# Half-width float32r matmuls, a reordered steady-state loop for the feed-forward and attention products, and constants spread over more SBUF pools

A Trainium2 kernel in Tile, reviewed for correctness before it was run.

## The reference

~~~python
import numpy as np
import jax
import jax.numpy as jnp
def _softmax(x, axis=-1):
    return jax.nn.softmax(x, axis=axis)
def _gelu(x):
    return jax.nn.gelu(x, approximate=True)
def _silu(x):
    return jax.nn.silu(x)
def _sigmoid(x):
    return jax.nn.sigmoid(x)
def _layernorm(x, axis=-1, eps=1e-05):
    m = jnp.mean(x, axis=axis, keepdims=True)
    v = jnp.var(x, axis=axis, keepdims=True)
    return (x - m) / jnp.sqrt(v + eps)
def _scatter_add(tgt, idx, src, axis=0):
    return tgt.at[idx].add(src)
def _segment_sum(src, seg, n):
    return jax.ops.segment_sum(src, seg, n)
kernel_name = 'mk_seq_postln_d1_jaxref_r4_24f4e8'
def setup_inputs(seed: int=0):
    np.random.seed(seed)
    _w = jnp.asarray
    def _L0_attn_setup():
        import jax, jax.numpy as jnp
        import numpy as np
        CHUNK = 32
        key = jax.random.key(seed)
        ks = jax.random.split(key, 7)
        B, T, D = (4, 2048, 256)
        s = 1.0 / np.sqrt(D)
        return {'x': jax.random.normal(ks[0], (B, T, D), jnp.float32), 'W_q': jax.random.normal(ks[1], (D, D), jnp.float32) * s, 'W_k': jax.random.normal(ks[2], (D, D), jnp.float32) * s, 'W_v': jax.random.normal(ks[3], (D, D), jnp.float32) * s, 'W_g': jax.random.normal(ks[4], (D, D), jnp.float32) * s, 'W_o': jax.random.normal(ks[5], (D, D), jnp.float32) * s, 'log_decay': jax.random.normal(ks[6], (D,), jnp.float32) * 0.1}
    _L0_attn_in = _L0_attn_setup()
    def _L0_ffn_setup():
        import jax, jax.numpy as jnp
        import numpy as np
        DIM = 256
        HIDDEN = 768
        SCALE = 1.0 / 127.0
        def _dequant(w_int, dtype):
            return w_int.astype(dtype) * jnp.asarray(SCALE, dtype)
        key = jax.random.key(seed)
        k_x, k_g, k_u, k_d = jax.random.split(key, 4)
        x = jax.random.normal(k_x, (4, 512, DIM), dtype=jnp.float32)
        w_gate = jax.random.randint(k_g, (HIDDEN, DIM), -127, 128, dtype=jnp.int32)
        w_up = jax.random.randint(k_u, (HIDDEN, DIM), -127, 128, dtype=jnp.int32)
        w_down = jax.random.randint(k_d, (DIM, HIDDEN), -127, 128, dtype=jnp.int32)
        return {'x': x, 'w_gate': w_gate, 'w_up': w_up, 'w_down': w_down}
    _L0_ffn_in = _L0_ffn_setup()
    _d = {'L0_attn_x': _L0_attn_in['x'], 'L0_attn_W_q': _L0_attn_in['W_q'], 'L0_attn_W_k': _L0_attn_in['W_k'], 'L0_attn_W_v': _L0_attn_in['W_v'], 'L0_attn_W_g': _L0_attn_in['W_g'], 'L0_attn_W_o': _L0_attn_in['W_o'], 'L0_attn_log_decay': _L0_attn_in['log_decay'], 'L0_ffn_w_gate': _L0_ffn_in['w_gate'], 'L0_ffn_w_up': _L0_ffn_in['w_up'], 'L0_ffn_w_down': _L0_ffn_in['w_down']}
    _x0 = _d['L0_attn_x']
    _d['L0_attn_x'] = jax.random.normal(jax.random.fold_in(jax.random.key(seed), 1), (4, 2048, 256), dtype=_x0.dtype)
    del _x0
    return _d
def reference(L0_attn_x, L0_attn_W_q, L0_attn_W_k, L0_attn_W_v, L0_attn_W_g, L0_attn_W_o, L0_attn_log_decay, L0_ffn_w_gate, L0_ffn_w_up, L0_ffn_w_down):
    def _L0_attn_ref(x, W_q, W_k, W_v, W_g, W_o, log_decay):
        import jax, jax.numpy as jnp
        import numpy as np
        CHUNK = 32
        B, T, D = x.shape
        C = CHUNK
        nc = T // C
        Q = x @ W_q.T
        K = x @ W_k.T
        V = x @ W_v.T
        decay = jax.lax.stop_gradient(jax.nn.sigmoid(log_decay[0]))
        pos = jnp.arange(C, dtype=x.dtype)
        diff = pos[:, None] - pos[None, :]
        mask = jnp.where(diff >= 0, decay ** diff, jnp.zeros((), x.dtype))
        Qc = Q.reshape(B, nc, C, D)
        Kc = K.reshape(B, nc, C, D)
        Vc = V.reshape(B, nc, C, D)
        S = jnp.einsum('bncd,bnkd->bnck', Qc, Kc) * mask
        O = jnp.einsum('bnck,bnkd->bncd', S, Vc).reshape(B, T, D)
        gate = jax.nn.sigmoid(x @ W_g.T)
        out = gate * O @ W_o.T + x
        return out
    def _L0_ffn_ref(x, w_gate, w_up, w_down):
        import jax, jax.numpy as jnp
        import numpy as np
        DIM = 256
        HIDDEN = 768
        SCALE = 1.0 / 127.0
        def _dequant(w_int, dtype):
            return w_int.astype(dtype) * jnp.asarray(SCALE, dtype)
        wg = _dequant(w_gate, x.dtype)
        wu = _dequant(w_up, x.dtype)
        wd = _dequant(w_down, x.dtype)
        gate = jnp.einsum('bsd,hd->bsh', x, wg)
        up = jnp.einsum('bsd,hd->bsh', x, wu)
        h = jax.nn.silu(gate) * up
        return jnp.einsum('bsh,dh->bsd', h, wd)
    x = L0_attn_x
    x = _layernorm(x + _L0_attn_ref(x, L0_attn_W_q, L0_attn_W_k, L0_attn_W_v, L0_attn_W_g, L0_attn_W_o, L0_attn_log_decay), axis=-1)
    x = _layernorm(x + _L0_ffn_ref(x, L0_ffn_w_gate, L0_ffn_w_up, L0_ffn_w_down), axis=-1)
    return x
~~~

## The kernel before

This version passed the check below.

Parts that the change does not touch are left out, as marked.

~~~python
from contextlib import ExitStack
import concourse.bass as bass
import concourse.tile as tile
from concourse import mybir
from concourse.masks import make_identity
from concourse._compat import with_exitstack
F32 = mybir.dt.float32
F32R = mybir.dt.float32r
F16 = mybir.dt.float16
I32 = mybir.dt.int32
AF = mybir.ActivationFunctionType
ALU = mybir.AluOpType
P = 128
CHUNK = 32
PAIR = 2 * CHUNK
SQ = 32
TB = 512
NG = TB // P
HB = TB // 2
SCALE = 1.0 / 127.0
EXACT = 128.0
H_UP = 2.0**23
EPS = 1e-5
U_UP = 2.0**4
HALF = 0.5
SHIFT = 2.0**12
TOP = 1.0 - 0.5 / SHIFT
WHOLE = 1.0 + 1.0 / SHIFT
WARM = 512, 256, 128
@with_exitstack
def kernel_body(
    ctx: ExitStack,
    tc: tile.TileContext,
    x: bass.AP,
# ... lines 35 to 45 left out
):
    nc = tc.nc
    NT, D = x.shape
    H = ffn_gT.shape[1]
    KD = D // P
    KH = H // P
    NB = NT // TB
    assert NB > 3
    const = ctx.enter_context(tc.tile_pool(name="const", bufs=1))
    setup = ctx.enter_context(tc.tile_pool(name="setup", bufs=2))
    xin = ctx.enter_context(tc.tile_pool(name="xin", bufs=2))
    work = ctx.enter_context(tc.tile_pool(name="work", bufs=2))
    norm = ctx.enter_context(tc.tile_pool(name="norm", bufs=4))
    moved = ctx.enter_context(tc.tile_pool(name="moved", bufs=1))
    acts = ctx.enter_context(tc.tile_pool(name="acts", bufs=H // P + 3))
    sums = ctx.enter_context(tc.tile_pool(name="sums", bufs=1))
    small = ctx.enter_context(tc.tile_pool(name="small", bufs=8))
    tiny = ctx.enter_context(tc.tile_pool(name="tiny", bufs=1))
    psum = ctx.enter_context(tc.tile_pool(name="psum", bufs=8, space=bass.MemoryType.PSUM))
    def in_turn(ins):
        tc.keep_in_program_order(ins)
    def bank(name):
        return psum.tile([P, TB], F32, tag="ps", name=name)
    def span(b, start):
        return slice(b * TB, (b + 1) * TB) if start is None else bass.ds(start, TB)
    def queue(start):
        return nc.sync if start is None else nc.gpsimd
    def load_xT(b, start=None, pieces=1):
        xt = xin.tile([P, KD, TB], F32, tag="xT", name=f"xT_{b}")
        src = xT[:, span(b, start)].rearrange("(k p) t -> p k t", p=P)
        n = KD // pieces
        for k in range(0, KD, n):
            queue(start).dma_start(xt[:, k : k + n, :], src[:, k : k + n, :])
        return xt
    def load_xn(b, start=None):
        xn = xin.tile([P, NG, D], F32, tag="x", name=f"x_{b}")
        src = x[span(b, start), :].rearrange("(g p) d -> p g d", p=P)
        queue(start).dma_start(xn, src)
        return xn
    def load_w(eng, w, name, pieces=1):
        k, n = w.shape[0] // P, w.shape[1]
        t = const.tile([P, k, n], w.dtype, tag=name, name=name)
        per = k // pieces
        for i in range(0, k, per):
            eng.dma_start(
                t[:, i : i + per, :], w.rearrange("(k p) n -> p k n", p=P)[:, i : i + per, :]
            )
        return t
    n_pieces = sum(w.shape[0] * w.shape[1] // (P * TB) for w in (ffn_gT, ffn_uT, ffn_dT))
    top = const.tile([P, n_pieces], F32, tag="top", name="top")
    decay = tiny.tile([P, 1], F32, tag="decay", name="decay")
    xTs, xns = {}, {}
    wg = load_w(nc.scalar, w_gT, "wg", pieces=KD)
    xTs[0] = load_xT(0, pieces=KD)
    wv = load_w(nc.scalar, w_vT, "wv")
    nc.scalar.dma_start(decay, log_decay[0:1, 0:1].to_broadcast([P, 1]))
    wq = load_w(nc.sync, w_q, "wq")
    wk = load_w(nc.scalar, w_k, "wk")
    xTs[1] = load_xT(1)
    wo = load_w(nc.sync, w_oT, "wo")
    xns[0] = load_xn(0)
    xns[1] = load_xn(1)
    def pieces_of(t, i):
        k, n = t.shape[1], t.shape[2]
        if n > D:
            return t[:, :, i * TB // k : (i + 1) * TB // k]
        return t[:, i * TB // n : (i + 1) * TB // n, :]
    def int_pieces(w):
        src = w.rearrange("(k p) n -> p k n", p=P)
        return [pieces_of(src, i) for i in range(src.shape[1] * src.shape[2] // TB)]
    def load_int(w, name):
        tiles = []
        for i, src in enumerate(int_pieces(w)):
            t = acts.tile(list(src.shape), I32, tag="u_hi", name=f"{name}_int_{i}")
# ... lines 120 to 122 left out
    ffn_int = [
        load_int(w, name) for w, name in ((ffn_gT, "fg"), (ffn_uT, "fu"), (ffn_dT, "fd"))
    ]
    pi = bank("pi")
    for n in WARM:
        nc.tensor.matmul(
            pi[:, :n],
            lhsT=nc.const_aps.tensor(0.0, [P, P]),
            rhs=nc.const_aps.tensor(0.0, [P, n]),
            start=True,
            stop=True,
        )
    ident = const.tile([P, P], F32, tag="ident", name="ident")
    make_identity(nc, ident)
    eps = tiny.tile([P, 1], F32, tag="eps", name="eps")
    nc.vector.memset(eps, EPS)
    half = tiny.tile([P, NG], F32, tag="half", name="half")
    nc.vector.memset(half, -0.5)
    m_sb = const.tile([P, KD, D], F32, tag="m", name="m_sb")
    def make_m():
        pm = bank("pm")
        for ec in range(KD):
            for dc in range(KD):
                in_turn(
                    nc.tensor.matmul(
                        pm[:, ec * D : (ec + 1) * D],
                        lhsT=wq[:, dc, ec * P : (ec + 1) * P],
                        rhs=wk[:, dc, :],
                        start=(dc == 0),
                        stop=(dc == KD - 1),
                    )
                )
        in_turn(nc.scalar.copy(m_sb.rearrange("p k n -> p (k n)"), pm))
    diff = const.tile([P, CHUNK], I32, tag="diff", name="diff")
    for g in range(P // CHUNK):
        nc.gpsimd.iota(
            diff[g * CHUNK : (g + 1) * CHUNK, :],
            pattern=[[1, CHUNK]],
            base=0,
            channel_multiplier=-1,
        )
    chunk_mask = const.tile([P, CHUNK], F32, tag="chunk_mask", name="chunk_mask")
    nc.vector.tensor_scalar(chunk_mask, diff, 0.0, None, ALU.is_ge)
    table = tiny.tile([P, 1], F32, tag="table", name="table")
    in_turn(nc.scalar.activation(table, eps, AF.Sigmoid))
    bits = []
    for i in range(CHUNK.bit_length() - 1):
        bit_int = setup.tile([P, CHUNK], I32, tag="bit_int", name=f"bit_int_{i}")
        in_turn(
            nc.vector.tensor_scalar(
                bit_int, diff, i, 1, ALU.logical_shift_right, ALU.bitwise_and
            )
        )
        bit, factor = (
            setup.tile([P, CHUNK], F32, tag=f"{tag}_{i}", bufs=1, name=f"{tag}_{i}")
# ... lines 178 to 182 left out
    def make_mask():
        in_turn(nc.scalar.activation(decay, decay, AF.Sigmoid))
        power = decay
        for i, (bit, factor) in enumerate(bits):
            in_turn(
                nc.vector.scalar_tensor_tensor(factor, bit, power, factor, ALU.mult, ALU.add)
            )
            in_turn(nc.vector.tensor_tensor(chunk_mask, chunk_mask, factor, ALU.mult))
            if i < len(bits) - 1:
                square = tiny.tile([P, 1], F32, tag=f"power_{i}", name=f"power_{i}")
                in_turn(nc.vector.tensor_tensor(square, power, power, ALU.mult))
                power = square
    sTs = [const.tile([P, NG, PAIR], F32, tag=f"sT_{i}", name=f"sT_{i}") for i in range(2)]
    for sT in sTs:
        nc.gpsimd.memset(sT, 0.0)
    def integers(w, w_int, name):
        k, n = w.shape[0] // P, w.shape[1]
        both = [
            const.tile([P, k, n], dtype, tag=f"{name}_{kind}", name=f"{name}_{kind}")
            for kind, dtype in (("hi", F32R), ("lo", F16))
        ]
        def cast(kind, which=range(len(w_int))):
            for i in which:
                in_turn(nc.scalar.copy(pieces_of(both[kind], i), w_int[i]))
        return both, cast
    def look_up(which):
        pieces = [piece for pieces in ffn_int for piece in pieces]
        for i in which:
            reduced = nc.vector.tensor_reduce(
                top[:, i : i + 1],
                pieces[i].rearrange("p k n -> p (k n)"),
                mybir.AxisListType.X,
                ALU.max,
                apply_absolute_value=True,
            )
            tc.keep_in_program_order(reduced)
    def wide_counter():
        wide = const.tile([P, top.shape[1]], F32, tag="wide", name="wide")
        in_turn(nc.vector.tensor_scalar(wide, top, EXACT, None, ALU.is_gt))
        ones = tiny.tile([P, 1], F32, tag="ones", name="ones")
        nc.vector.memset(ones, 1.0)
        def count_wide():
            pw = bank("pw")[:1, : top.shape[1]]
            in_turn(nc.tensor.matmul(pw, lhsT=ones, rhs=wide, start=True, stop=True))
            count = tiny.tile([1, 1], F32, tag="count", name="count")
            in_turn(nc.vector.tensor_reduce(count, pw, mybir.AxisListType.X, ALU.add))
# ... lines 229 to 236 left out
    def no_moments(name):
        return small.tile([P, NG, 2], F32, tag="mv", name=f"mv_{name}")
    def moments(r, name, groups=range(NG), order=free, mv=None):
        mv = no_moments(name) if mv is None else mv
        for g in groups:
            st = small.tile([P, 6], F32, tag="st", name=f"st_{name}_{g}")
# ... lines 243 to 245 left out
    def root(mv, name, on_r=1.0, groups=range(NG), order=free):
        std = small.tile([P, NG], F32, tag="rstd", name=f"rstd_{name}")
        span = slice(groups[0], groups[-1] + 1)
        order(
            nc.scalar.activation(
# ... lines 251 to 254 left out
    def layer_norm(r, name, on_r=1.0, on_dst=1.0, mv=None):
        mv = moments(r, name) if mv is None else mv
        rstd = root(mv, name, on_r)
        nc.vector.reciprocal(rstd, rstd)
# ... lines 259 to 272 left out
    def scale_and_shift(mv, std, kind, name, eng=nc.gpsimd, order=free):
        on_r, on_dst = kind
        scale, minus, shift = (
            small.tile([P, NG], F32, tag=tag, name=f"{tag}_{name}")
# ... lines 277 to 283 left out
    def iterated_scale_and_shift(mv, kind, name):
        on_r, on_dst = kind
        def column(tag):
            return small.tile([P, NG], F32, tag=tag, bufs=2, name=f"{tag}_{name}")
# ... lines 288 to 298 left out
        )
        nc.gpsimd.tensor_tensor(y, v, half, ALU.pow)
        nc.gpsimd.tensor_scalar(minus, mv[:, :, 0], -1.0, None, ALU.mult)
        times(t, y, y)
# ... lines 303 to 314 left out
                    bias=shift[:, g : g + 1],
                    scale=scale[:, g : g + 1],
                )
            )
    def weight_parts(w, name, tags):
        hi, lo = (
            const.tile([P, KD, D], F32R, tag=tag, name=f"{name}_{kind}")
            for tag, kind in zip(tags, ("hi", "lo"))
        )
        in_turn(nc.scalar.mul(hi, w, TOP))
        in_turn(nc.gpsimd.tensor_tensor(lo, w, hi.bitcast(F32), ALU.subtract))
        w_parts[name] = [hi, lo]
    def weight_up(name):
        lo = w_parts[name][1]
        in_turn(nc.scalar.mul(lo, lo.bitcast(F32), SHIFT))
    def weight_gap(name):
        hi, lo = w_parts[name]
        gap = const.tile([P, KD, D], F32R, tag=name, name=f"{name}_gap")
        in_turn(nc.gpsimd.tensor_tensor(gap, hi.bitcast(F32), lo.bitcast(F32), ALU.subtract))
        w_parts[name].append(gap)
    def pieces_of_tokens(t, name):
        hi, lo, gap = parts = [
            sums.tile([P, KD, TB], F32R, tag=f"{name[0]}_{kind}", name=f"{name}_{kind}")
            for kind in ("hi", "lo", "gap")
        ]
        def high(k):
            in_turn(nc.scalar.mul(hi[:, k, :], t[:, k, :], TOP))
        def low(k):
            whole = hi[:, k, :].bitcast(F32)
            in_turn(nc.gpsimd.tensor_tensor(lo[:, k, :], t[:, k, :], whole, ALU.subtract))
        def difference(k):
            whole = hi[:, k, :].bitcast(F32)
            in_turn(
                nc.vector.scalar_tensor_tensor(
                    gap[:, k, :], whole, -WHOLE, t[:, k, :], ALU.mult, ALU.add
                )
            )
        return parts, high, low, difference
    def token_parts(t, name):
        parts, high, low, difference = pieces_of_tokens(t, name)
        for k in range(KD):
            high(k)
            low(k)
        return parts, lambda: [difference(k) for k in range(KD)]
    def feature_major(a, b):
        def product(i, pb, kind):
            for k in range(KD):
                in_turn(
                    nc.tensor.matmul(
                        pb,
                        lhsT=a[kind][:, k, i * P : (i + 1) * P],
                        rhs=b[kind][:, k, :],
                        start=kind + k == 0,
                        stop=True,
                        skip_group_check=True,
                    )
                )
        return product
    def token_major(a, b):
        per = TB // D
        def product(i, pb, kind):
            for k in range(KD):
                for j in range(per):
                    g = i * per + j
                    in_turn(
                        nc.tensor.matmul(
                            pb[:, j * D : (j + 1) * D],
                            lhsT=b[kind][:, k, g * P : (g + 1) * P],
                            rhs=a[kind][:, k, :],
                            start=kind + k + j == 0,
                            stop=True,
                            skip_group_check=True,
                        )
                    )
        return product
    def three(name, product, finish):
        banks = [bank(f"p{i}_{name}") for i in range(2)]
        for i, pb in enumerate(banks):
            product(i, pb, 0)
            product(i, pb, 1)
            in_turn(nc.scalar.mul(pb, pb, WHOLE))
        def others(hold=False):
            for i, pb in enumerate(banks):
                product(i, pb, 2)
                if not hold:
                    finish(i, pb)
            return lambda: [finish(i, pb) for i, pb in enumerate(banks)]
        return others
    w_parts = {}
    def split_gate(b, x_parts):
        sg = work.tile([P, KD, TB], F32, tag="sg", name=f"sg_{b}")
        def finish(i, pb):
            in_turn(nc.scalar.activation(sg[:, i, :], pb, AF.Tanh, scale=HALF))
        return sg, three(f"g_{b}", feature_major(w_parts["wg"], x_parts), finish)
    def split_y(b, x_parts):
        yT = work.tile([P, KD, TB], F32, tag="yT", name=f"yT_{b}")
        def finish(i, pb):
            in_steady_turn(nc.vector.tensor_copy(yT[:, i, :], pb))
        return yT, three(f"y_{b}", feature_major(w_parts["m"], x_parts), finish)
    def split_v(b, x_parts):
        v = work.tile([P, NG, D], F32, tag="v", name=f"v_{b}")
        per = TB // D
        def finish(i, pb):
            in_turn(nc.scalar.copy(flat(v, slice(i * per, (i + 1) * per)), pb))
        return v, three(f"v_{b}", token_major(w_parts["wv"], x_parts), finish)
    def attn_gate(b):
        xt = xTs[b]
        sg = work.tile([P, KD, TB], F32, tag="sg", name=f"sg_{b}")
# ... lines 423 to 437 left out
    def attn_y(b):
        xt = xTs[b]
        yT = work.tile([P, KD, TB], F32, tag="yT", name=f"yT_{b}")
# ... lines 441 to 453 left out
    def attn_v(b, between=None):
        xt = xTs[b]
        v = work.tile([P, NG, D], F32, tag="v", name=f"v_{b}")
# ... lines 457 to 527 left out
    def attn_values(b, sT, v, sg, by_half=False):
        goT = work.tile([P, KD, TB], F32, tag="goT", bufs=1, name=f"goT_{b}")
# ... lines 530 to 567 left out
    def project_back_late(b, parts, ws, name):
        per = TB // D
        banks = [bank(f"{name}_{b}_{h}") for h in range(NG // per)]
        hi, lo = (list(zip(part, w)) for part, w in zip(parts, ws))
        def product(g, part, w, first=False):
            in_turn(
                nc.tensor.matmul(
# ... lines 575 to 581 left out
            )
        def high(chunks):
            for i in chunks:
                for g in range(NG):
                    product(g, *hi[i], first=i == 0)
        def low():
            for h in range(NG // per):
                for term in lo:
# ... lines 590 to 597 left out
    def attn_residual(b, goT, beside=None):
        xn = xns.pop(b)
        r = norm.tile([P, NG, D], F32, tag="h", name=f"h_{b}")
# ... lines 601 to 622 left out
    def split_out(b, go_parts):
        xn = xns.pop(b)
        r = norm.tile([P, NG, D], F32, tag="h", name=f"h_{b}")
# ... lines 626 to 636 left out
    def transpose_h(b, h, up=H_UP):
        up = H_UP / up
        hi = work.tile([P, KD, TB], F32R, tag="hT_hi", name=f"hT_hi_{b}")
        lo = work.tile([P, KD, TB], F16, tag="hT_lo", name=f"hT_lo_{b}")
        for dc in range(KD):
            pt = bank(f"pt_{b}_{dc}")
            for g in range(NG):
                in_turn(
                    nc.tensor.transpose(
                        pt[:, g * P : (g + 1) * P], h[:, g, dc * P : (dc + 1) * P], ident
                    )
# ... lines 648 to 655 left out
    NQ = P // SQ
    def move_h(b, h):
        sq = moved.tile([P, D // SQ, NG, SQ], F32, tag="sq", name=f"sq_{b}")
# ... lines 659 to 664 left out
        hT = moved.tile([P, KD, NQ, NG * SQ], F32, tag="hT", name=f"hT_{b}")
        for q in range(NQ):
            for j in range(NQ):
                nc.sync.dma_start(
                    hT[j * SQ : (j + 1) * SQ, :, q, :],
                    sq[q * SQ : (q + 1) * SQ, j::NQ, :, :].rearrange(
                        "p k g t -> p k (g t)"
                    ),
                )
        return hT
    def split_h(b, hT):
        hi = work.tile([P, KD, TB], F32R, tag="hT_hi", name=f"hT_hi_{b}")
        lo = work.tile([P, KD, TB], F16, tag="hT_lo", name=f"hT_lo_{b}")
        for dc in range(KD):
            whole = hT[:, dc, :, :].rearrange("p q (g t) -> p g q t", g=NG)
            in_order = [
                part[:, dc, :].rearrange("p (g q t) -> p g q t", g=NG, q=NQ)
                for part in (hi, lo)
            ]
            tc.keep_in_program_order(nc.scalar.copy(in_order[0], whole))
            nc.gpsimd.tensor_tensor(
                in_order[1], whole, in_order[0].bitcast(F32), ALU.subtract
            )
        return hi, lo
    late_splits, lagging = [], False
    def no_more_splits():
        while late_splits:
            late_splits.pop(0)()
    def ffn_up(b, hT, uT, chunks, cols=slice(0, TB), held=False, low_first=False):
        n = cols.stop - cols.start
        for hc in chunks:
            pg = bank(f"fg_{b}_{hc}_{cols.start}")[:, :n]
            pu = bank(f"fu_{b}_{hc}_{cols.start}")[:, :n]
            kinds = (1, 0) if hc % 2 or low_first else (0, 1)
            for kind in kinds:
                for pb, w in ((pg, fg), (pu, fu)):
                    for dc in range(KD):
                        product = nc.tensor.matmul(
                            pb,
                            lhsT=w[kind][:, dc, hc * P : (hc + 1) * P],
                            rhs=hT[kind][:, dc, cols],
                            start=(kind == kinds[0] and dc == 0),
                            stop=(kind == kinds[1] and dc == KD - 1),
                        )
                        in_turn(product)
            s = work.tile([P, n], F32, tag="s", name=f"s_{b}_{hc}")
            in_turn(nc.scalar.activation(s, pg, AF.Silu, scale=SCALE / H_UP))
            no_more_splits()
            if len(uT[0]) == hc:
                for kind, dtype, tiles in zip(("hi", "lo"), (F32R, F16), uT):
                    tiles.append(
                        acts.tile([P, TB], dtype, tag=f"u_{kind}", name=f"u_{kind}_{b}_{hc}")
                    )
            def multiply(hc=hc, pu=pu, s=s):
                u = work.tile([P, n], F32, tag="u", bufs=3, name=f"u_{b}_{hc}")
                in_steady_turn(
                    nc.vector.scalar_tensor_tensor(u, pu, U_UP / H_UP, s, ALU.mult, ALU.mult)
                )
                hi, lo = uT[0][hc][:, cols], uT[1][hc][:, cols]
                def split():
                    in_steady_turn(nc.scalar.copy(hi, u))
                    in_steady_turn(nc.gpsimd.tensor_tensor(lo, u, hi.bitcast(F32), ALU.subtract))
                if lagging:
                    late_splits.append(split)
                else:
                    split()
            if held:
                return multiply
            multiply()
    def early_and_late(parts, ws):
        hi, lo = (list(zip(part, w)) for part, w in zip(parts, ws))
        return hi[:-2] + lo[:-2], hi[-2:] + lo[-2:]
    def ffn_down(b, uT, h, between=None, chunkwise=False, amid=None, begun=None):
        r = work.tile([P, NG, D], F32, tag="r2", name=f"r2_{b}")
# ... lines 739 to 741 left out
        def begin():
            nonlocal made
            if between is not None:
                made = between()
        def residual(gs, pb):
# ... lines 747 to 751 left out
            moments(r, f"f{b}", range(gs.start, gs.stop), order, mv)
            if begun is None and gs.start == 0:
                begin()
        ws = [chunked(w) for w in fd]
        if chunkwise:
            per = TB // D
            banks = [bank(f"fdn_{b}_{k}") for k in range(NG // per)]
            for late, terms in enumerate(early_and_late(uT, ws)):
                if late and amid is not None:
                    made = amid()
                for k, pb in enumerate(banks):
                    for i, (part, w) in enumerate(terms):
                        for j in range(per):
                            g = k * per + j
                            product = nc.tensor.matmul(
                                pb[:, j * D : (j + 1) * D],
                                lhsT=part[:, g * P : (g + 1) * P],
                                rhs=w,
                                start=late + i + j == 0,
                                stop=True,
                                skip_group_check=True,
                            )
                            in_turn(product)
                    if late:
                        residual(slice(k * per, (k + 1) * per), pb)
        else:
            if begun is not None:
                high, low, chunks = begun
                high(chunks)
# ... lines 781 to 791 left out
    def finish(b, r, start=None):
        layer_norm(r, f"f{b}", on_r=H_UP)
        store(b, r, start)
    def inverse(std, cols, on_r=1.0):
        in_turn(nc.vector.reciprocal(std[:, cols], std[:, cols]))
        if on_r != 1:
# ... lines 798 to 864 left out
    scales_h = iterated_scale_and_shift(mv, of_h, "h_0")
    v, rest = split_v(2, x_parts)
    cast_fu(1)
    goT = attn_values(1, sT_1, v_1, sg_1)
    rest()
    go_parts, go_gaps = token_parts(goT, "go_1")
    yT, y_rest = split_y(2, x_parts)
    go_gaps()
    sg, g_rest = split_gate(2, x_parts)
    normalize(hs[0], *scales_h)
    y_rest()
    look_up(range(6, n_pieces))
    count_wide = wide_counter()
    gate = g_rest(hold=True)
    hs[1], out_rest = split_out(1, go_parts)
    hTs[0] = transpose_h(0, hs[0])
    count = count_wide()
    n_wide_early = tiny.tile([1, 1], I32, tag="n_wide_early", name="n_wide_early")
    in_turn(nc.vector.tensor_copy(n_wide_early, count))
    gate()
    x_parts, x_gaps = token_parts(xTs[3], "x_3")
    def up_now(b, hT, uT, hc):
        ffn_up(b, hT, uT, range(hc, hc + 1))
    def up_with_cast(b, hT, uT, hc, kind, pieces):
        multiply = ffn_up(b, hT, uT, range(hc, hc + 1), held=True)
        if b == 0:
            cast_fd(kind, pieces)
        multiply()
    uT_0 = [], []
    mv = out_rest(lambda: up_with_cast(0, hTs[0], uT_0, 0, 0, range(2)))
    scales_h = iterated_scale_and_shift(mv, of_h, "h_1")
    ahead = None, v, sg
    scales_out = r_out = None
    for b in range(NB - 2):
        n = b + 2
        m = b + 3
        more = m < NB
        xns[n] = load_xn(n)
        if b and m + 1 < NB:
            xTs[m + 1] = load_xT(m + 1)
        hT = hTs.pop(b)
        uT = ([], []) if b else uT_0
        sT, v, sg = ahead
        if not more:
            scales_next = iterated_scale_and_shift(mv_out, of_out, f"out_{b}")
        if b:
            normalize(hs[b + 1], *scales_h)
            up_now(b, hT, uT, 0)
        multiply = ffn_up(b, hT, uT, range(1, 2), held=True)
        if b:
            moving = move_h(b + 1, hs[b + 1])
        else:
            cast_fd(0, range(2, 3))
            multiply()
            x_gaps()
            sT = attn_scores(n, yT)
            xTs[m + 1] = load_xT(m + 1)
        if more:
            yT, y_rest = split_y(m, x_parts)
        if b:
            multiply()
        if not more:
            goT = attn_values(n, sT, v, sg)
        multiply = ffn_up(b, hT, uT, range(2, 3), held=True)
        if b > 1:
            normalize(r_before, *scales_out, range(NG // 2))
        multiply()
        if more:
            y_rest()
        if b == 0:
            normalize(hs[b + 1], *scales_h)
            moving = move_h(b + 1, hs[b + 1])
        if not more:
            go_parts, go_gaps = token_parts(goT, f"go_{n}")
        multiply = ffn_up(b, hT, uT, range(3, 4), held=True)
        if b > 1:
            normalize(r_before, *scales_out, range(NG // 2, NG))
        multiply()
        if b > 1:
            store(b - 2, r_before)
        if more:
            sT_next = attn_scores(m, yT)
            goT = attn_values(n, sT, v, sg)
            multiply = ffn_up(b, hT, uT, range(4, 5), held=True, low_first=True)
            go_parts, go_gaps = token_parts(goT, f"go_{n}")
            if b == 0:
                cast_fd(1, range(1))
            multiply()
            go_gaps()
            v_next, v_rest = split_v(m, x_parts)
            sg_next, g_rest = split_gate(m, x_parts)
            v_rest()
            late = b > 0
            if late:
                g_rest()
                if m + 1 < NB:
                    x_parts, x_high, x_low, x_difference = pieces_of_tokens(
                        xTs[m + 1], f"x_{m + 1}"
                    )
                    x_high(0)
                multiply = ffn_up(b, hT, uT, range(5, 6), held=True)
                if m + 1 < NB:
                    x_high(1)
                    x_difference(0)
                multiply()
                if m + 1 < NB:
                    x_difference(1)
            else:
                if b == 0:
                    cast_fd(1, range(1, 2))
                up_with_cast(b, hT, uT, 5, 1, range(2, 3))
        else:
            up_now(b, hT, uT, 4)
            go_gaps()
        r_before = r_out
        if more:
            hs[n], out_rest = split_out(n, go_parts)
            if b:
                hTs[b + 1] = split_h(b + 1, moving)
            begun = None
            if late:
                high, low = project_back_late(b, uT, [chunked(w) for w in fd], "fdn")
                high(range(2))
                begun = high, low, range(2, KH)
            else:
                g_rest()
            mv_h = out_rest()
            if b == 0:
                hTs[b + 1] = split_h(b + 1, moving)
            ahead = sT_next, v_next, sg_next
            if m + 1 < NB:
                if late:
                    for k in range(KD):
                        x_low(k)
                else:
                    x_parts, x_gaps = token_parts(xTs[m + 1], f"x_{m + 1}")
            std_h = root_in_turn(mv_h, of_h, f"h_{b}")
            if b:
                mv_before, std_before = mv_out, root_in_turn(mv_out, of_out, f"out_{b}")
            back_to_silu()
            def between():
                scales = scale_and_shift(
                    mv_h, std_h, of_h, f"h_{b}", nc.vector, in_turn
                )
                if m + 1 < NB and not late:
                    x_gaps()
                return scales
            r_out, mv_out, scales_h = ffn_down(b, uT, hs.pop(b), between, begun=begun)
            if b:
                scales_out = scale_and_shift(mv_before, std_before, of_out, f"out_{b}")
        else:
            multiply = ffn_up(b, hT, uT, range(5, KH), held=True)
            hs[n], out_rest = split_out(n, go_parts)
            multiply()
            hTs[b + 1] = split_h(b + 1, moving)
            scales_out = scales_next
# ... lines 1021 to 1033 left out
    def store_groups(b, r, groups, eng=nc.sync):
        tokens = slice(b * TB + groups[0] * P, b * TB + (groups[-1] + 1) * P)
        dst = out[tokens, :].rearrange("(g p) d -> p g d", p=P)
        in_turn(eng.dma_start(dst, r[:, groups[0] : groups[-1] + 1, :]))
    def up(b, uT, *chunks):
        ffn_up(b, hTs[b], uT, range(*chunks))
    def up_beside(b, uT, hc, r, groups, cols=slice(0, TB)):
        multiply = ffn_up(b, hTs[b], uT, range(hc, hc + 1), cols, held=True)
        normalize(r, *scales_out, groups)
# ... lines 1043 to 1093 left out
    r = work.tile([P, NG, D], F32, tag="r2", name=f"r2_{last}")
# ... lines 1095 to 1100 left out
    def shift_of(eng, g, mv, std):
        shift = small.tile([P, 1], F32, tag="shift_last", name=f"shift_{last}_{g}")
# ... lines 1103 to 1140 left out
    stats = [small.tile([P, 6], F32, tag="st", name=f"st_last_{g}") for g in range(NG)]
# ... lines 1142 to 1174 left out
    def wide_group(start, weights):
        wide_g, wide_u, wide_d = weights
        tokens = bass.ds(start, P)
        def features(pool, tag, name):
            bufs = {"bufs": 1} if tag == "goT" else {}
            return pool.tile([P, KD, TB], F32, tag=tag, name=f"{name}_w", **bufs)[:, :, :P]
        def row(pool, tag, name):
            return pool.tile([P, NG, D], F32, tag=tag, name=f"{name}_w")[:, 0, :]
        def products(pb, pairs):
            for i, (lhsT, rhs) in enumerate(pairs):
                nc.tensor.matmul(
                    pb, lhsT=lhsT, rhs=rhs, start=(i == 0), stop=(i == len(pairs) - 1)
                )
            return pb
        def part(dc):
            return slice(dc * P, (dc + 1) * P)
        xt = features(xin, "xT", "xT")
# ... lines 1192 to 1233 left out
        def normed(r, name, on_r=1.0):
            st = small.tile([P, 6], F32, tag="st", name=f"st_{name}")
# ... lines 1236 to 1250 left out
        for hc in range(KH):
            pg, pu = (
                products(
                    bank(f"{name}_w_{hc}")[:, :P],
                    [
                        (w[hc * P // D][:, dc, hc * P % D : hc * P % D + P], hT[:, dc, :])
                        for dc in range(KD)
                    ],
                )
                for name, w in (("fg", wide_g), ("fu", wide_u))
            )
            s = work.tile([P, TB], F32, tag="s", name=f"s_w_{hc}")[:, :P]
            nc.scalar.activation(s, pg, AF.Silu)
            u = acts.tile([P, TB], F32, tag="u_hi", name=f"u_w_{hc}")[:, :P]
            nc.vector.tensor_tensor(u, pu, s, ALU.mult)
            uT.append(u)
        r = row(work, "r2", "r2")
        rows = [piece[:, k, :] for piece in wide_d for k in range(TB // D)]
        pd = products(bank("pd_w")[:, :D], list(zip(uT, rows)))
        nc.vector.tensor_tensor(r, pd, h, ALU.add)
        normed(r, "fw")
        nc.gpsimd.dma_start(out[tokens, :], r)
    n_wide = tiny.tile([1, 1], I32, tag="n_wide", name="n_wide")
    in_turn(nc.vector.tensor_copy(n_wide, count))
    of_others = loaded(n_wide, [e for e in mybir.ALL_ENGINES if e != mybir.EngineType.SP])
    wide_any = bass.RuntimeValue.of_register_unchecked(
        bass.RegisterHandles(of_sync.handles + of_others.handles),
        min_val=0,
        max_val=top.shape[1] * P,
    )
    with tc.If(wide_any > 0, preferred_fallthrough_block=False):
        homes = [
            pool.tile([P, KD, TB], F32, tag=tag, name=f"wide_{i}")
            for i, (pool, tag) in enumerate(
                ((work, "hT_hi"), (work, "hT_hi"), (sums, "x_hi"), (sums, "x_lo"))
            )
        ]
        last_home = work.tile([P, TB], F32, tag="hT_lo", name="wide_last")
        room = [t[:, k, :] for t in homes for k in range(KD)] + [last_home]
        weights = []
        for w in (ffn_gT, ffn_uT, ffn_dT):
            weights.append([])
            for src in int_pieces(w):
                t = room.pop(0).rearrange("p (k n) -> p k n", n=D)
                nc.gpsimd.dma_start(t.bitcast(I32), src)
                nc.vector.tensor_scalar(t, t.bitcast(I32), SCALE, None, ALU.mult)
                weights[-1].append(t)
        for name, (hi, lo, _) in w_parts.items():
            given[name] = const.tile([P, KD, D], F32, tag=name, name=f"{name}_whole")
            nc.vector.scalar_tensor_tensor(
                given[name], lo.bitcast(F32), 1 / SHIFT, hi.bitcast(F32), ALU.mult, ALU.add
            )
        with tc.For_i(0, NT, P) as start:
            wide_group(start, weights)
def kernel(**inputs):
# ... lines 1306 to 1312 left out
    x = get("L0_attn_x")
    flat = x.reshape(-1, x.shape[-1])
    given = {
        "x": flat,
        "xT": flat.T,
# ... lines 1318 to 1326 left out
    }
    nc = _bacc.Bacc("TRN2", target_bir_lowering=False, num_devices=1)
    arrays, args = {}, []
    for name, a in given.items():
        a = _np.ascontiguousarray(a)
        arrays[f"in_{name}_dram"] = a
        args.append(
            nc.dram_tensor(
                f"in_{name}_dram", a.shape, _mybir.dt.from_np(a.dtype), kind="ExternalInput"
            ).ap()
        )
    args.append(nc.dram_tensor("out_0_dram", flat.shape, F32, kind="ExternalOutput").ap())
    with _tile.TileContext(nc) as tc:
        kernel_body(tc, *args)
    r = _run(nc, [arrays], core_ids=[0])
    return r.results[0]["out_0_dram"].reshape(x.shape)
~~~

## The change

The change cuts the float32r products of the gate, the key/query product and the feed-forward up-projection into 256-column halves, while the fp16 low parts stay 512 wide. The feed-forward step is split into separately callable high, low and activation pieces. The steady-state loop can then issue the low parts of two chunks back to back and interleave the gate and value products between the rest. Several constant tiles move from one pool into three further single-buffer pools, one of them chosen by tag.

~~~diff
--- before.py
+++ after.py
@@ -51,8 +51,11 @@
     KH = H // P
     NB = NT // TB
     assert NB > 3
     const = ctx.enter_context(tc.tile_pool(name="const", bufs=1))
+    steps = ctx.enter_context(tc.tile_pool(name="steps", bufs=1))
+    still = ctx.enter_context(tc.tile_pool(name="still", bufs=1))
+    apart = ctx.enter_context(tc.tile_pool(name="apart", bufs=1))
     setup = ctx.enter_context(tc.tile_pool(name="setup", bufs=2))
     xin = ctx.enter_context(tc.tile_pool(name="xin", bufs=2))
     work = ctx.enter_context(tc.tile_pool(name="work", bufs=2))
     norm = ctx.enter_context(tc.tile_pool(name="norm", bufs=4))
@@ -63,8 +66,10 @@
     tiny = ctx.enter_context(tc.tile_pool(name="tiny", bufs=1))
     psum = ctx.enter_context(tc.tile_pool(name="psum", bufs=8, space=bass.MemoryType.PSUM))
     def in_turn(ins):
         tc.keep_in_program_order(ins)
+    def home(tag):
+        return still if tag[:2] in ("fg", "fu", "wg") or tag in ("m", "wq", "wk") else const
     def bank(name):
         return psum.tile([P, TB], F32, tag="ps", name=name)
     def span(b, start):
         return slice(b * TB, (b + 1) * TB) if start is None else bass.ds(start, TB)
@@ -83,9 +88,9 @@
         queue(start).dma_start(xn, src)
         return xn
     def load_w(eng, w, name, pieces=1):
         k, n = w.shape[0] // P, w.shape[1]
-        t = const.tile([P, k, n], w.dtype, tag=name, name=name)
+        t = home(name).tile([P, k, n], w.dtype, tag=name, name=name)
         per = k // pieces
         for i in range(0, k, per):
             eng.dma_start(
                 t[:, i : i + per, :], w.rearrange("(k p) n -> p k n", p=P)[:, i : i + per, :]
@@ -137,9 +142,9 @@
     eps = tiny.tile([P, 1], F32, tag="eps", name="eps")
     nc.vector.memset(eps, EPS)
     half = tiny.tile([P, NG], F32, tag="half", name="half")
     nc.vector.memset(half, -0.5)
-    m_sb = const.tile([P, KD, D], F32, tag="m", name="m_sb")
+    m_sb = home("m").tile([P, KD, D], F32, tag="m", name="m_sb")
     def make_m():
         pm = bank("pm")
         for ec in range(KD):
             for dc in range(KD):
@@ -152,17 +157,17 @@
                         stop=(dc == KD - 1),
                     )
                 )
         in_turn(nc.scalar.copy(m_sb.rearrange("p k n -> p (k n)"), pm))
-    diff = const.tile([P, CHUNK], I32, tag="diff", name="diff")
+    diff = steps.tile([P, CHUNK], I32, tag="diff", name="diff")
     for g in range(P // CHUNK):
         nc.gpsimd.iota(
             diff[g * CHUNK : (g + 1) * CHUNK, :],
             pattern=[[1, CHUNK]],
             base=0,
             channel_multiplier=-1,
         )
-    chunk_mask = const.tile([P, CHUNK], F32, tag="chunk_mask", name="chunk_mask")
+    chunk_mask = apart.tile([P, CHUNK], F32, tag="chunk_mask", name="chunk_mask")
     nc.vector.tensor_scalar(chunk_mask, diff, 0.0, None, ALU.is_ge)
     table = tiny.tile([P, 1], F32, tag="table", name="table")
     in_turn(nc.scalar.activation(table, eps, AF.Sigmoid))
     bits = []
@@ -197,9 +202,9 @@
         nc.gpsimd.memset(sT, 0.0)
     def integers(w, w_int, name):
         k, n = w.shape[0] // P, w.shape[1]
         both = [
-            const.tile([P, k, n], dtype, tag=f"{name}_{kind}", name=f"{name}_{kind}")
+            home(name).tile([P, k, n], dtype, tag=f"{name}_{kind}", name=f"{name}_{kind}")
             for kind, dtype in (("hi", F32R), ("lo", F16))
         ]
         def cast(kind, which=range(len(w_int))):
             for i in which:
@@ -216,9 +221,9 @@
                 apply_absolute_value=True,
             )
             tc.keep_in_program_order(reduced)
     def wide_counter():
-        wide = const.tile([P, top.shape[1]], F32, tag="wide", name="wide")
+        wide = apart.tile([P, top.shape[1]], F32, tag="wide", name="wide")
         in_turn(nc.vector.tensor_scalar(wide, top, EXACT, None, ALU.is_gt))
         ones = tiny.tile([P, 1], F32, tag="ones", name="ones")
         nc.vector.memset(ones, 1.0)
         def count_wide():
@@ -317,9 +322,9 @@
                 )
             )
     def weight_parts(w, name, tags):
         hi, lo = (
-            const.tile([P, KD, D], F32R, tag=tag, name=f"{name}_{kind}")
+            home(tag).tile([P, KD, D], F32R, tag=tag, name=f"{name}_{kind}")
             for tag, kind in zip(tags, ("hi", "lo"))
         )
         in_turn(nc.scalar.mul(hi, w, TOP))
         in_turn(nc.gpsimd.tensor_tensor(lo, w, hi.bitcast(F32), ALU.subtract))
@@ -328,9 +333,9 @@
         lo = w_parts[name][1]
         in_turn(nc.scalar.mul(lo, lo.bitcast(F32), SHIFT))
     def weight_gap(name):
         hi, lo = w_parts[name]
-        gap = const.tile([P, KD, D], F32R, tag=name, name=f"{name}_gap")
+        gap = home(name).tile([P, KD, D], F32R, tag=name, name=f"{name}_gap")
         in_turn(nc.gpsimd.tensor_tensor(gap, hi.bitcast(F32), lo.bitcast(F32), ALU.subtract))
         w_parts[name].append(gap)
     def pieces_of_tokens(t, name):
         hi, lo, gap = parts = [
@@ -355,21 +360,24 @@
         for k in range(KD):
             high(k)
             low(k)
         return parts, lambda: [difference(k) for k in range(KD)]
+    def halves(cols):
+        return [slice(i, i + HB) for i in range(cols.start, cols.stop, HB)]
     def feature_major(a, b):
         def product(i, pb, kind):
             for k in range(KD):
-                in_turn(
-                    nc.tensor.matmul(
-                        pb,
-                        lhsT=a[kind][:, k, i * P : (i + 1) * P],
-                        rhs=b[kind][:, k, :],
-                        start=kind + k == 0,
-                        stop=True,
-                        skip_group_check=True,
+                for half in halves(slice(0, TB)):
+                    in_turn(
+                        nc.tensor.matmul(
+                            pb[:, half],
+                            lhsT=a[kind][:, k, i * P : (i + 1) * P],
+                            rhs=b[kind][:, k, half],
+                            start=kind + k + half.start == 0,
+                            stop=True,
+                            skip_group_check=True,
+                        )
                     )
-                )
         return product
     def token_major(a, b):
         per = TB // D
         def product(i, pb, kind):
@@ -689,34 +697,38 @@
     late_splits, lagging = [], False
     def no_more_splits():
         while late_splits:
             late_splits.pop(0)()
-    def ffn_up(b, hT, uT, chunks, cols=slice(0, TB), held=False, low_first=False):
+    def ffn_pieces(b, hT, uT, hc, cols=slice(0, TB)):
         n = cols.stop - cols.start
-        for hc in chunks:
-            pg = bank(f"fg_{b}_{hc}_{cols.start}")[:, :n]
-            pu = bank(f"fu_{b}_{hc}_{cols.start}")[:, :n]
-            kinds = (1, 0) if hc % 2 or low_first else (0, 1)
-            for kind in kinds:
-                for pb, w in ((pg, fg), (pu, fu)):
-                    for dc in range(KD):
+        pg = bank(f"fg_{b}_{hc}_{cols.start}")[:, :n]
+        pu = bank(f"fu_{b}_{hc}_{cols.start}")[:, :n]
+        fresh = [pg, pu]
+        def products(kind):
+            for i, (pb, w) in enumerate(((pg, fg), (pu, fu))):
+                for dc in range(KD):
+                    for part in [cols] if kind else halves(cols):
                         product = nc.tensor.matmul(
-                            pb,
+                            pb[:, part.start - cols.start : part.stop - cols.start],
                             lhsT=w[kind][:, dc, hc * P : (hc + 1) * P],
-                            rhs=hT[kind][:, dc, cols],
-                            start=(kind == kinds[0] and dc == 0),
-                            stop=(kind == kinds[1] and dc == KD - 1),
+                            rhs=hT[kind][:, dc, part],
+                            start=len(fresh) > 1 - i,
+                            stop=True,
+                            skip_group_check=True,
                         )
                         in_turn(product)
+                        if len(fresh) > 1 - i:
+                            fresh.pop()
+        def activate():
             s = work.tile([P, n], F32, tag="s", name=f"s_{b}_{hc}")
             in_turn(nc.scalar.activation(s, pg, AF.Silu, scale=SCALE / H_UP))
             no_more_splits()
             if len(uT[0]) == hc:
                 for kind, dtype, tiles in zip(("hi", "lo"), (F32R, F16), uT):
                     tiles.append(
                         acts.tile([P, TB], dtype, tag=f"u_{kind}", name=f"u_{kind}_{b}_{hc}")
                     )
-            def multiply(hc=hc, pu=pu, s=s):
+            def multiply():
                 u = work.tile([P, n], F32, tag="u", bufs=3, name=f"u_{b}_{hc}")
                 in_steady_turn(
                     nc.vector.scalar_tensor_tensor(u, pu, U_UP / H_UP, s, ALU.mult, ALU.mult)
                 )
@@ -727,8 +739,16 @@
                 if lagging:
                     late_splits.append(split)
                 else:
                     split()
+            return multiply
+        return lambda: products(0), lambda: products(1), activate
+    def ffn_up(b, hT, uT, chunks, cols=slice(0, TB), held=False, low_first=None):
+        for hc in chunks:
+            high, low, activate = ffn_pieces(b, hT, uT, hc, cols)
+            for products in (low, high) if (hc % 2 if low_first is None else low_first) else (high, low):
+                products()
+            multiply = activate()
             if held:
                 return multiply
             multiply()
     def early_and_late(parts, ws):
@@ -906,12 +926,25 @@
         uT = ([], []) if b else uT_0
         sT, v, sg = ahead
         if not more:
             scales_next = iterated_scale_and_shift(mv_out, of_out, f"out_{b}")
+        late = more and b > 0
+        def pieces(hc):
+            return ffn_pieces(b, hT, uT, hc)
         if b:
             normalize(hs[b + 1], *scales_h)
-            up_now(b, hT, uT, 0)
-        multiply = ffn_up(b, hT, uT, range(1, 2), held=True)
+        if late:
+            (high_0, low_0, silu_0), (high_1, low_1, silu_1) = pieces(0), pieces(1)
+            low_0()
+            low_1()
+            high_0()
+            silu_0()()
+            high_1()
+            multiply = silu_1()
+        else:
+            if b:
+                up_now(b, hT, uT, 0)
+            multiply = ffn_up(b, hT, uT, range(1, 2), held=True)
         if b:
             moving = move_h(b + 1, hs[b + 1])
         else:
             cast_fd(0, range(2, 3))
@@ -935,44 +968,51 @@
             normalize(hs[b + 1], *scales_h)
             moving = move_h(b + 1, hs[b + 1])
         if not more:
             go_parts, go_gaps = token_parts(goT, f"go_{n}")
-        multiply = ffn_up(b, hT, uT, range(3, 4), held=True)
+        multiply = ffn_up(b, hT, uT, range(3, 4), held=True, low_first=not late)
         if b > 1:
             normalize(r_before, *scales_out, range(NG // 2, NG))
         multiply()
         if b > 1:
             store(b - 2, r_before)
         if more:
             sT_next = attn_scores(m, yT)
             goT = attn_values(n, sT, v, sg)
-            multiply = ffn_up(b, hT, uT, range(4, 5), held=True, low_first=True)
-            go_parts, go_gaps = token_parts(goT, f"go_{n}")
-            if b == 0:
-                cast_fd(1, range(1))
-            multiply()
-            go_gaps()
-            v_next, v_rest = split_v(m, x_parts)
-            sg_next, g_rest = split_gate(m, x_parts)
-            v_rest()
-            late = b > 0
             if late:
+                (high_4, low_4, silu_4), (high_5, low_5, silu_5) = pieces(4), pieces(5)
+                low_4()
+                low_5()
+                go_parts, go_gaps = token_parts(goT, f"go_{n}")
+                high_4()
+                silu_4()()
+                go_gaps()
+                sg_next, g_rest = split_gate(m, x_parts)
+                v_next, v_rest = split_v(m, x_parts)
                 g_rest()
+                high_5()
+                multiply = silu_5()
+                v_rest()
                 if m + 1 < NB:
                     x_parts, x_high, x_low, x_difference = pieces_of_tokens(
                         xTs[m + 1], f"x_{m + 1}"
                     )
-                    x_high(0)
-                multiply = ffn_up(b, hT, uT, range(5, 6), held=True)
-                if m + 1 < NB:
-                    x_high(1)
+                    for k in range(KD):
+                        x_high(k)
                     x_difference(0)
                 multiply()
                 if m + 1 < NB:
                     x_difference(1)
             else:
-                if b == 0:
-                    cast_fd(1, range(1, 2))
+                multiply = ffn_up(b, hT, uT, range(4, 5), held=True, low_first=True)
+                go_parts, go_gaps = token_parts(goT, f"go_{n}")
+                cast_fd(1, range(1))
+                multiply()
+                go_gaps()
+                v_next, v_rest = split_v(m, x_parts)
+                sg_next, g_rest = split_gate(m, x_parts)
+                v_rest()
+                cast_fd(1, range(1, 2))
                 up_with_cast(b, hT, uT, 5, 1, range(2, 3))
         else:
             up_now(b, hT, uT, 4)
             go_gaps()
@@ -1295,9 +1335,9 @@
                 nc.gpsimd.dma_start(t.bitcast(I32), src)
                 nc.vector.tensor_scalar(t, t.bitcast(I32), SCALE, None, ALU.mult)
                 weights[-1].append(t)
         for name, (hi, lo, _) in w_parts.items():
-            given[name] = const.tile([P, KD, D], F32, tag=name, name=f"{name}_whole")
+            given[name] = home(name).tile([P, KD, D], F32, tag=name, name=f"{name}_whole")
             nc.vector.scalar_tensor_tensor(
                 given[name], lo.bitcast(F32), 1 / SHIFT, hi.bitcast(F32), ALU.mult, ALU.add
             )
         with tc.For_i(0, NT, P) as start:
~~~

## The check

The check is the build for the chip, then a run in the instruction-level simulator with its race detector on. The run must end, and the outputs must be finite and agree with the reference within bounds. The ways it can end:

A. it passes
B. a data race: two accesses to the same memory (SBUF, PSUM or DRAM) that nothing orders, a PSUM bank conflict among them
C. a semaphore race: a wait that different increments can meet, or an increment or clear that is not ordered with a wait and can change what the wait sees
D. deadlock or hang: instructions wait on each other for ever, whether the build finds the cycle, the simulator stops, or the run times out
E. NaN or inf turns up in an output or on the way
F. wrong values: finite, but they differ from the reference by more than the check allows
G. a read of memory that was never written or still holds another tile's data, or an access out of bounds
H. the build refuses the kernel: no space, an operand or instruction that the hardware rules do not allow, or a check of the builder such as low-precision accumulation
I. the chip stops the program with an error

## The review, before the run

**Accumulation flags, the riskiest part.**
- In `feature_major`, `start=kind + k + half.start == 0` is true only for kind 0, k 0, first half.
- The Trainium skill's PSUM page says a first-matmul flag clears the written-bits of the whole 2 KiB bank on the quadrants written. All outputs here have 128 partitions, and `bank` is exactly 512 fp32 columns. The second half therefore finds clear bits and overwrites, and k=1 and kinds 1 and 2 add. `token_major` already relied on this with two 256-column outputs per bank.
- `three` scales the bank on ScalarE between kinds 1 and 2. That leaves the bits set, so kind 2 still adds.
- In `ffn_pieces`, `fresh` has length 2. For `pg`, `len(fresh) > 1` holds once and the pop leaves 1. For `pu`, `len(fresh) > 0` holds once and the pop leaves 0. The second `products` call never starts a bank again, whichever kind goes first.
- All these matmuls go through `in_turn`, so the starting half cannot be overtaken.

**Column slices.** `halves(cols)` steps by `HB` = 256. It is right for 512 columns and for either 256-column half, with `part.start - cols.start` rebasing the output. A 128-column `cols` in the unseen tail would overrun. The existing `HB` suggests the tail uses halves.

**PSUM slots (8), trips b = 1..12.**
- `low_0`, `low_1`: 4 banks. `silu_0()()` leaves 2, and `silu_1()` leaves only `pu1`.
- `split_y` makes 3. `multiply()` leaves 2, chunk 2 makes 4, and then its `multiply()` and `y_rest()` leave 0.
- `low_4`, `low_5`: 4. `silu_4()()` leaves 2, `split_gate` makes 4, `split_v` makes 6.
- `g_rest` leaves 4, `silu_5()` 3, `v_rest` 1, `multiply()` 0.
- `split_out` and `project_back_late` then take 4. No first write needs a bank whose last reader comes later in program order, so no cycle forms.

**Single-buffer sums tiles.** `x_high(k)` for block m+1 reuses the `x_hi` slot. Its old readers (`low` and `difference` in `pieces_of_tokens`, `split_y`, `split_gate`, `split_v`) are all traced before it. `x_difference` reuses `x_gap`, read last by `v_rest()`, which also comes first. `x_low` stays after these. `go_parts` has its previous readers in the preceding trip.

**Other rings.** `s` (2) holds at most one delayed tile plus the next. `u` is created only in `multiply`. `uT` is appended in order 0, 1, …, 4, 5, so `len(uT[0]) == hc` holds. `sg` and `v` have two slots, and their older tiles were consumed by `attn_values(n, sT, v, sg)`.

**Edge trips.**
- b = 0 keeps its old order: `low_first=not late` gives True for chunk 3, and the casts are unchanged.
- b = 13 has `more` false, so `late` is False and the old path runs.
- b = 12 has m+1 = NB. The x splitting is skipped, while `v_rest()` and `multiply()` still run.
- `g_rest()` runs exactly once on either branch.
- The `low_first=None` default reproduces the odd/even rule.

**Pools.** `home` depends only on the tag, and `load_w`, `weight_parts`, `weight_gap` and the wide fallback all use it. A reused tag such as `wg` or `m` therefore meets its own slot. The same tiles exist as before, so SBUF demand is essentially unchanged. It is already large, and extra pool padding is the only new cost, if there is any.

**Names.** `half` inside `product` is local and leaves the -0.5 tile alone. `pieces` does not collide with the local in `look_up`.

**Numerics.** Only the fp32 summation order of low against high changes, which is far below a visible error after the layer norm.

**Least trust.** The widths given to `ffn_up` in the tail that is not shown, and then the slot order around `pieces(4), pieces(5)`, which the count above closes.

Chances: A 83%, B 2%, C 1%, D 4%, E 1%, F 3%, G 2%, H 4%, I 0%.

Forecast: A

## The result

The version passed the check. It also gave the right result on a Trainium2 chip.

## Which parts matter

Each of these was run through the same check:

- the change without its part at lines 141 to 201 (from `m_sb = const.tile([P, KD, D], F32, tag="m", name="m_sb")`) of the kernel before: was refused by the build ("ValueError: Not enough space for pool "small" with 2.0625 kb per partition, max_allocated=0 in MemoryType.SB. There was 1.46875 kb per partition left /   Pool allocated at kernel.py:65 /   line 1380, in kernel: kernel_body(tc, *args)")

## Why

**Two column halves in one bank.** `feature_major` now writes each bank as two 256-column outputs.
- Its flag is `start=kind + k + half.start == 0`, so only the first half of the first product starts the bank. The Trainium skill's PSUM page says a starting matmul clears the written-bits of the whole 2 KiB bank on the quadrants it writes. The second half therefore finds clear bits and overwrites, and every later product adds.
- Keeping the old `start=kind + k == 0` would have broken this. The second half's start would clear the first half's bits, and the k = 1 product on the first half would overwrite the k = 0 term. That would give finite wrong values (not run).
- `in_turn` around each matmul keeps the starting half in front of the others.

**The `fresh` list.** In `ffn_pieces` the two banks are started by `start=len(fresh) > 1 - i`.
- The list goes from 2 to 1 at the first product on `pg`, and from 1 to 0 at the first on `pu`.
- Both `products(0)` and `products(1)` share that list, so either kind may come first and the second never starts again.
- A list made inside `products` would have restarted the banks at the second kind and thrown the first kind away (not run).

**Chunks 4 and 5 taken apart.**
- The low products of both run early, but `silu_4()()` still precedes `silu_5()`. This keeps `if len(uT[0]) == hc:` true for each chunk. With the two exchanged, chunk 5 would find four entries, append none, and its `uT[0][hc]` would fail.
- In the printed part of a late trip, six banks of eight are the most held, after `split_v`. `g_rest()`, `silu_5()`, `v_rest()` and `multiply()` then free them.

**Token parts with one slot.** `x_high(k)` and `x_difference(0)` for block m+1 write the single `x_hi` and `x_gap` slots. They stand after `v_rest()`, the last reader of the old gap. The old high part is last read inside `split_gate` and `split_v`, which are earlier still. Filling the next gap before `v_rest()` would ask for a slot whose last reader comes later in the code.

**Tags and pools.** This is what the run with a part left out tests.
- Undoing lines 141 to 201 returns `m_sb`, `diff`, `chunk_mask` and the tiles of `integers` to `const`, while `weight_gap` keeps `home(name).tile(...)`. `split_y` uses all three parts of `w_parts["m"]`, so `weight_gap` is called for `m`. Tag `m` then has a slot in `const` and another in `still`.
- A `[P, KD, D]` F32 tile takes 2 × 256 × 4 = 2048 bytes per partition. The build reported 1.46875 kb left where `small` needs 2.0625 kb, a shortfall of 0.59375 kb.
- Without the second `m` slot, about 3.47 kb would be left before `small`, if the rest lies the same, and about 1.4 kb after it. So in an SBUF this full every user of the tag `m` has to name one pool, and the printed lines of the change do this.

**Not settled.** The left-out run undid several tiles together, so the 2 KB is arithmetic and not an isolated run. Putting all of these tiles back into `const` was not run on this version. The weights lie within ±127 and the test is `top` above `EXACT = 128.0`, so the inputs leave the fallback under `tc.If(wide_any > 0, ...)` untaken; its `home(name)` line was built but not exercised. Nothing shown says whether the reordering is faster.

## On a chip

The Trainium skill's PSUM page says data and written-bits persist from earlier kernels, so on the chip a bank without a starting matmul would add to stale data wherever an earlier matmul left the bit set. In the printed code each changed bank is started once, and the one chip run shown gave the right result.

## The review in hindsight

The forecast was right. Two steps decided it. One was the flag count: "For `pg`, `len(fresh) > 1` holds once and the pop leaves 1." The other was the pool check: "A reused tag such as `wg` or `m` therefore meets its own slot." The second is the point on which the left-out run turned, since by the arithmetic above a split tag exhausted SBUF.

One real weakness lies in the space argument. "It is already large, and extra pool padding is the only new cost" gives no number. The review could have said that a stray `m` tile costs 2 KB per partition, and that a tag used from two pools is allocated twice. It placed least trust in the hidden widths and the PSUM order, whereas the one run with a part left out turned on the pool choice. The 4% for a build refusal was nevertheless reasonable, because the printed lines do route every user of those tags through `home`.

## What to carry to other kernels

When tiles move between pools, look for every place that allocates under the same tag: a tag used in two pools gets slots in both, and in a nearly full SBUF one 2 KB copy can make the build refuse a later pool. When a matmul is cut into column pieces inside one PSUM bank and the products of the pieces are interleaved, let only the first piece of the first product start the bank, and check that nothing overtakes it and that the other pieces lie in the quadrants it writes, because a start clears the written-bits of the whole bank on those quadrants. When products are pulled apart and reordered, recount who starts each bank and who last reads each single-slot tile.
